# A change to a kernel

A Trainium2 kernel in Tile. Each change is traced through the code before it is run; then its result is given, and at the end why.

## The kernel

This version passes the check below. Lines that stand in the diff are not repeated here, as marked.

~~~python
from contextlib import ExitStack
import concourse.bass as bass
import concourse.tile as tile
from concourse import mybir
from concourse.bass import ts
from concourse.masks import make_identity
from concourse._compat import with_exitstack
F32 = mybir.dt.float32
AF = mybir.ActivationFunctionType
ALU = mybir.AluOpType
AX = mybir.AxisListType
PSUM = bass.MemoryType.PSUM
DRAM = bass.MemoryType.DRAM
P = 128
NS = 16
DR = 16
DCONV = 4
NE = 7
TOPK = 3
EPS = 1e-5
NG = 2
I32 = mybir.dt.int32
CW, CB, DTB, DD, AL = 0, 4, 5, 6, 7
NPAR = 7 + NS
@with_exitstack
def gated_ssm_moe(
    ctx: ExitStack,
    tc: tile.TileContext,
    x: bass.AP,
    ctxT: bass.AP,
    g: bass.AP,
    in_wT: bass.AP,
    par: bass.AP,
    x_wT: bass.AP,
    dt_wT: bass.AP,
    w1: bass.AP,
    wg: bass.AP,
    w2: bass.AP,
    ws1: bass.AP,
    wsg: bass.AP,
    ws2: bass.AP,
    gate_w: bass.AP,
    gate_bb: bass.AP,
    out: bass.AP,
):
    nc = tc.nc
    B, L, D = x.shape
    NC = D // P
    NK = ctxT.shape[1] // P
    NX = DR + 2 * NS
    NFULL = L * TOPK // P + 1
    NSLOT = (L * TOPK + NE * (P - 1)) // P
    const = ctx.enter_context(tc.tile_pool(name="const", bufs=1))
    one = ctx.enter_context(tc.tile_pool(name="one", bufs=1))
    two = ctx.enter_context(tc.tile_pool(name="two", bufs=2))
    store = ctx.enter_context(tc.tile_pool(name="store", bufs=1, space=DRAM))
    wpool = ctx.enter_context(tc.tile_pool(name="weights", bufs=2))
    small = ctx.enter_context(tc.tile_pool(name="small", bufs=2))
    dram = ctx.enter_context(tc.tile_pool(name="dram", bufs=2, space=DRAM))
    ps_h = ctx.enter_context(tc.tile_pool(name="ps_h", bufs=1, space=PSUM))
    ps_o = ctx.enter_context(tc.tile_pool(name="ps_o", bufs=1, space=PSUM))
# ... lines 62 to 69 stand in the diff
    nc.sync.dma_start(x_w, x_wT.rearrange("(c p) k -> p c k", p=P))
    dt_w = const.tile([DR, D], F32, tag="dt_w", name="dt_w")
# ... lines 72 to 83 stand in the diff
        nc.gpsimd.memset(tie[:, e, 0:e], 1.0)
    before = const.tile([P, P], F32, tag="before", name="before")
    nc.gpsimd.memset(before, 1.0)
    nc.gpsimd.affine_select(
        before, before, pattern=[[1, P]], compare_op=ALU.is_gt, fill=0.0, base=0, channel_multiplier=-1
    )
    every = const.tile([P, P], F32, tag="every", name="every")
    nc.gpsimd.memset(every, 1.0)
    full_at = const.tile([P, NC], F32, tag="full_at", name="full_at")
    nc.gpsimd.iota(full_at, pattern=[[P, NC]], base=0, channel_multiplier=0,
                   allow_small_or_imprecise_dtypes=True)
    slot_no = const.tile([P, NSLOT], F32, tag="slot_no", name="slot_no")
    nc.gpsimd.iota(slot_no, pattern=[[1, NSLOT]], base=0, channel_multiplier=0,
                   allow_small_or_imprecise_dtypes=True)
# ... lines 98 to 271 stand in the diff
        bj = bp.unsqueeze(2).to_broadcast(full)
        be = bp.unsqueeze(3).to_broadcast(full)
        nc.vector.tensor_tensor(gt, bj, be, ALU.is_gt)
        nc.vector.tensor_tensor(eq, bj, be, ALU.is_equal)
        nc.vector.tensor_tensor(eq, eq, tie.unsqueeze(1).to_broadcast(full), ALU.mult)
# ... lines 277 to 296 stand in the diff
        nc.vector.tensor_tensor(
            filled,
            off[:, NC, :].unsqueeze(2).to_broadcast([P, NE, NC]),
            full_at.unsqueeze(1).to_broadcast([P, NE, NC]),
            ALU.is_gt,
        )
        tiles = tile_("tiles", [NE])
        nc.vector.tensor_reduce(tiles, filled, AX.X, ALU.add)
        upto = tile_("upto", [NE])
        nc.vector.tensor_tensor_scan(upto, every[:, 0:NE], tiles, 0.0, ALU.mult, ALU.add)
        nc.vector.tensor_tensor(tiles, upto, tiles, ALU.subtract)
        pos = tile_("pos", [NC, NE])
        nc.vector.tensor_tensor(pos, pc[:, 0], off[:, 0:NC, :], ALU.add)
# ... lines 310 to 333 stand in the diff
            slot_no.unsqueeze(2).to_broadcast([P, NSLOT, NE]),
            upto.unsqueeze(1).to_broadcast([P, NSLOT, NE]),
            ALU.is_ge,
        )
        expert = tile_("expert", [NSLOT])
        nc.vector.tensor_reduce(expert, past, AX.X, ALU.add)
# ... lines 340 to 473 stand in the diff
    import concourse.tile as _tile
    from concourse import mybir as _mybir
    from concourse.bass_utils import run_bass_kernel_spmd as _run
    a = {k: _np.asarray(v) for k, v in inputs.items()}
    pre = "L0_xattn_"
    nch = a[pre + "D"].shape[0]
    col = lambda v: v.reshape(nch, -1)
    par = _np.concatenate(
        [col(a[pre + k]) for k in ("conv_w", "conv_b", "dt_proj_b", "D", "A_log")], axis=1
    )
    par = par.reshape(nch // P, P, NPAR).transpose(1, 0, 2)
    f = "L0_ffn_"
    ins = [
        ("x", a["x"]),
        ("ctxT", a["ctx_1024"].transpose(0, 2, 1)),
        ("g", _np.stack([a["g_xattn"], a["g_ffn"]], axis=1)),
        ("in_wT", a[pre + "in_proj_w"].T),
        ("par", par),
        ("x_wT", a[pre + "x_proj_w"].T),
        ("dt_wT", a[pre + "dt_proj_w"].T),
        ("w1", a[f + "W1"]), ("wg", a[f + "Wg"]), ("w2", a[f + "W2"]),
        ("ws1", a[f + "Ws1"]), ("wsg", a[f + "Wsg"]), ("ws2", a[f + "Ws2"]),
        ("gate_w", a[f + "gate_w"]),
        ("gate_bb", _np.concatenate([a[f + "gate_b"], a[f + "biases"]])[None, :]),
    ]
    nc = _bacc.Bacc("TRN2", target_bir_lowering=False, num_devices=1)
    arrays, args = {}, []
    for name, v in ins:
        v = _np.ascontiguousarray(v)
        arrays[f"in_{name}_dram"] = v
        args.append(
            nc.dram_tensor(f"in_{name}_dram", v.shape, _mybir.dt.from_np(v.dtype), kind="ExternalInput").ap()
        )
    args.append(nc.dram_tensor("out_0_dram", a["x"].shape, _mybir.dt.float32, kind="ExternalOutput").ap())
    with _tile.TileContext(nc) as tc:
        gated_ssm_moe(tc, *args)
    r = _run(nc, [arrays], core_ids=[0])
    return r.results[0]["out_0_dram"]
~~~

## The check

Each version is built for the chip and then run in the instruction-level simulator with its race detector on. The run must end, and the outputs must be finite and agree with the reference within bounds. A version can fail by a data race, a semaphore race, a deadlock, NaN or inf, wrong values, a read of memory that it has not written, or a refusal by the build. The simulator fills memory that was never written with NaN and refuses most reads of bytes that still belong to an earlier tile. Tile gives a tile its slot at its first write; tiles of one tag take their slots in the order in which the code first writes them, while other ready work may be reordered; a deadlock over slots is found when the kernel is built.

## Change 1, to the kernel above

~~~diff
--- before.py
+++ after.py
@@ -62,8 +62,18 @@
     ps_t = ctx.enter_context(tc.tile_pool(name="ps_t", bufs=2, space=PSUM))
     ps_s = ctx.enter_context(tc.tile_pool(name="ps_s", bufs=1, space=PSUM))
     ps_a = ctx.enter_context(tc.tile_pool(name="ps_a", bufs=2, space=PSUM))
+    ctx.enter_context(tc.manual_schedule())
     in_w = const.tile([P, NK, D], F32, tag="in_w", name="in_w")
     nc.sync.dma_start(in_w, in_wT.rearrange("(k p) e -> p k e", p=P))
+    def load_ctx(b):
+        cT = one.tile([P, NK, L], F32, tag="cT", name=f"cT_{b}")
+        nc.sync.dma_start(cT, ctxT[b].rearrange("(k p) l -> p k l", p=P))
+        return cT
+    def load_x(b):
+        xx = two.tile([P, NC, D], F32, tag="xx", name=f"xx_{b}")
+        nc.sync.dma_start(xx, x[b].rearrange("(c p) d -> p c d", p=P))
+        return xx
+    ctxs, xxs = {0: load_ctx(0)}, {}
     pr = const.tile([P, NC, NPAR], F32, tag="pr", name="pr")
     nc.sync.dma_start(pr, par)
     x_w = const.tile([P, NC, NX], F32, tag="x_w", name="x_w")
@@ -72,12 +82,17 @@
     nc.sync.dma_start(dt_w, dt_wT)
     gs = const.tile([P, 2], F32, tag="gs", name="gs")
     nc.sync.dma_start(gs, g.to_broadcast([P, 2]))
+    xxs[0] = load_x(0)
     gw = const.tile([P, NC, NE], F32, tag="gw", name="gw")
-    gbb = const.tile([P, 2, NE], F32, tag="gbb", name="gbb")
+    nc.sync.dma_start(gw, gate_w.rearrange("(c p) e -> p c e", p=P))
+    gb = const.tile([NE, 1], F32, tag="gb", name="gb")
+    nc.sync.dma_start(gb, gate_bb[:, 0:NE].rearrange("o e -> e o"))
+    bias = const.tile([P, NE], F32, tag="bias", name="bias")
+    nc.sync.dma_start(bias, gate_bb[:, NE : 2 * NE].to_broadcast([P, NE]))
+    mhalf = const.tile([P, NC], F32, tag="mhalf", name="mhalf")
+    nc.gpsimd.memset(mhalf, -0.5)
     ident = const.tile([P, P], F32, tag="ident", name="ident")
     make_identity(nc, ident)
-    mhalf = const.tile([P, NC], F32, tag="mhalf", name="mhalf")
-    nc.gpsimd.memset(mhalf, -0.5)
     tie = const.tile([P, NE, NE], F32, tag="tie", name="tie")
     nc.gpsimd.memset(tie, 0.0)
     for e in range(1, NE):
@@ -98,174 +113,192 @@
     choice = const.tile([P, TOPK], F32, tag="choice", name="choice")
     nc.gpsimd.iota(choice, pattern=[[1, TOPK]], base=0, channel_multiplier=0,
                    allow_small_or_imprecise_dtypes=True)
-    xs = store.tile([NSLOT * P, D], F32, tag="xs", name="xs")
+    xs = [store.tile([NSLOT * P, D], F32, tag=f"xs{k}", name=f"xs{k}") for k in range(2)]
     ys = store.tile([NSLOT * P, D], F32, tag="ys", name="ys")
     empty = two.tile([P, D], F32, tag="xn", bufs=NC, name="empty")
     nc.gpsimd.memset(empty, 0.0)
-    nc.scalar.dma_start(
-        xs.rearrange("(i p) d -> p i d", p=P), empty.unsqueeze(1).to_broadcast([P, NSLOT, D])
-    )
-    nc.scalar.dma_start(
-        ys[NFULL * P :, :].rearrange("(i p) d -> p i d", p=P),
-        empty.unsqueeze(1).to_broadcast([P, NSLOT - NFULL, D]),
-    )
+    def clear():
+        for dst, n in ((xs[0], 0), (ys, NFULL), (xs[1], 0)):
+            nc.sync.dma_start(
+                dst[n * P :, :].rearrange("(i p) d -> p i d", p=P),
+                empty.unsqueeze(1).to_broadcast([P, NSLOT - n, D]),
+            )
     tg = const.tile([P, 2], F32, tag="tg", name="tg")
     nc.scalar.activation(tg, gs, AF.Tanh)
     a_neg = const.tile([P, NC, NS], F32, tag="a_neg", name="a_neg")
     nc.scalar.activation(a_neg, pr[:, :, AL : AL + NS], AF.Exp)
-    nc.vector.tensor_scalar(a_neg, a_neg, -1.0, None, ALU.mult)
-    def norm_stats(xx, what):
-        st = small.tile([P, NC, 6], F32, tag="st", name=f"st_{what}")
-        mv = small.tile([P, NC, 2], F32, tag=f"mv{what[0]}", name=f"mv_{what}")
-        for c in range(NC):
-            nc.vector.bn_stats(st[:, c, :], xx[:, c, :])
-            nc.vector.bn_aggr(mv[:, c, :], st[:, c, :])
+    def stats(st, mv, xx, c):
+        nc.vector.bn_stats(st[:, c, :], xx[:, c, :])
+        nc.vector.bn_aggr(mv[:, c, :], st[:, c, :])
+    def row_scale(mv, what):
         ve = small.tile([P, NC], F32, tag="ve", name=f"ve_{what}")
         nc.vector.tensor_scalar(ve, mv[:, :, 1], EPS, None, ALU.add)
         rstd = small.tile([P, NC], F32, tag=f"rstd{what[0]}", name=f"rstd_{what}")
         nc.gpsimd.tensor_tensor(rstd, ve, mhalf, ALU.pow)
-        return mv, rstd
-    def load(b):
-        cT = one.tile([P, NK, L], F32, tag="cT", name=f"cT_{b}")
-        nc.sync.dma_start(cT, ctxT[b].rearrange("(k p) l -> p k l", p=P))
-        xx = two.tile([P, NC, D], F32, tag="xx", name=f"xx_{b}")
-        nc.sync.dma_start(xx, x[b].rearrange("(c p) d -> p c d", p=P))
-        return cT, xx
-    def ssm(b, cT, xx, done):
-        mv, rstd = norm_stats(xx, f"z_{b}")
-        nmr = small.tile([P, NC], F32, tag="nmr", name=f"nmr_{b}")
+        nmr = small.tile([P, NC], F32, tag=f"nmr{what[0]}", name=f"nmr_{what}")
         nc.vector.scalar_tensor_tensor(nmr, mv[:, :, 0], -1.0, rstd, ALU.mult, ALU.mult)
+        return rstd, nmr
+    state = {}
+    def pre(b):
+        cT = ctxs.pop(b)
         u = one.tile([P, NC, L], F32, tag="u", name=f"u_{b}")
+        xcs = []
+        def silu(c):
+            nc.scalar.activation(u[:, c, :], xcs[c], AF.Silu)
         for c in range(NC):
-            pin = ps_s.tile([P, L], F32, tag="s", name=f"pin_{b}_{c}")
+            pin = spare(f"pin_{b}_{c}")
             for k in range(NK):
                 nc.tensor.matmul(pin, in_w[:, k, ts(c, P)], cT[:, k, :], start=(k == 0), stop=(k == NK - 1))
-            xp = two.tile([P, L + DCONV - 1], F32, tag="xp", name=f"xp_{b}_{c}")
-            nc.gpsimd.memset(xp[:, 0 : DCONV - 1], 0.0)
-            nc.scalar.copy(xp[:, DCONV - 1 :], pin)
             xc = two.tile([P, L], F32, tag="t", bufs=3, name=f"xc_{b}_{c}")
+            xcs.append(xc)
             last = CW + DCONV - 1
-            nc.vector.tensor_scalar(
-                xc, xp[:, DCONV - 1 :], pr[:, c, last : last + 1], pr[:, c, CB : CB + 1], ALU.mult, ALU.add
+            nc.scalar.activation(
+                xc, pin, AF.Identity, bias=pr[:, c, CB : CB + 1], scale=pr[:, c, last : last + 1]
             )
-            for k in range(DCONV - 1):
+            for k in range(1, DCONV):
                 nc.vector.scalar_tensor_tensor(
-                    xc, xp[:, k : k + L], pr[:, c, CW + k : CW + k + 1], xc, ALU.mult, ALU.add
+                    xc[:, k:], pin[:, 0 : L - k], pr[:, c, last - k : last - k + 1], xc[:, k:],
+                    ALU.mult, ALU.add,
                 )
-            nc.scalar.activation(u[:, c, :], xc, AF.Silu)
-            yield
-        pxd = ps_s.tile([P, L], F32, tag="s", name=f"pxd_{b}")
+            if c > 0:
+                silu(c - 1)
+            yield 2.3
+        silu(NC - 1)
+        pxd = spare(f"pxd_{b}")
         for c in range(NC):
             nc.tensor.matmul(pxd[:NX, :], x_w[:, c, :], u[:, c, :], start=(c == 0), stop=(c == NC - 1))
         xd = one.tile([NX, L], F32, tag="xd", name=f"xd_{b}")
         nc.scalar.copy(xd, pxd[:NX, :])
         rows = dram.tile([2, NS, L], F32, tag="rows", name=f"rows_{b}")
         nc.sync.dma_start(rows.rearrange("k n l -> (k n) l"), xd[DR:NX, :])
+        bcs = {0: load_bc(b, rows, 0), NG: load_bc(b, rows, NG)}
+        yield 2.0
         delta = one.tile([P, NC, L], F32, tag="delta", name=f"delta_{b}")
         y = one.tile([P, NC, L], F32, tag="y", name=f"y_{b}")
         z = [two.tile([P, NG, L], F32, tag="h", name=f"z_{b}_{i}") for i in range(NC // NG)]
         for c in range(NC):
-            pdt = ps_s.tile([P, L], F32, tag="s", name=f"pdt_{b}_{c}")
+            pdt = spare(f"pdt_{b}_{c}")
             nc.tensor.matmul(pdt, dt_w[:, ts(c, P)], xd[0:DR, :], start=True, stop=True)
-            nc.vector.tensor_scalar(delta[:, c, :], pdt, pr[:, c, DTB : DTB + 1], None, ALU.add)
-            zc = z[c // NG][:, c % NG, :]
-            nc.vector.scalar_tensor_tensor(zc, delta[:, c, :], -1.0, delta[:, c, :], ALU.mult, ALU.min)
-            nc.scalar.activation(zc, zc, AF.Exp)
-        yield
+            dtb = pr[:, c, DTB : DTB + 1]
+            nc.scalar.activation(z[c // NG][:, c % NG, :], pdt, AF.Abs, bias=dtb)
+            nc.scalar.activation(delta[:, c, :], pdt, AF.Relu, bias=dtb)
+            yield 1.0
+        for i in range(NC // NG):
+            nc.scalar.activation(z[i], z[i], AF.Exp, scale=-1.0)
+        yield 1.5
         for i in range(NC // NG):
             nc.scalar.activation(y[:, i * NG : (i + 1) * NG, :], z[i], AF.Ln, bias=1.0)
+        yield 1.0
         for c in range(NC):
             zc = z[c // NG][:, c % NG, :]
             wm = two.tile([P, L], F32, tag="t", bufs=3, name=f"wm_{b}_{c}")
-            nc.vector.tensor_scalar(wm, zc, 1.0, -1.0, ALU.add, ALU.add)
-            nc.vector.tensor_tensor(wm, zc, wm, ALU.subtract)
-            nc.vector.tensor_tensor(wm, wm, y[:, c, :], ALU.add)
-            nc.vector.scalar_tensor_tensor(delta[:, c, :], delta[:, c, :], 0.0, wm, ALU.max, ALU.add)
-            nc.vector.tensor_scalar(y[:, c, :], u[:, c, :], pr[:, c, DD : DD + 1], None, ALU.mult)
+            nc.vector.tensor_scalar(wm, zc, 1.0, None, ALU.add)
+            nc.vector.scalar_tensor_tensor(wm, wm, 1.0, zc, ALU.subtract, ALU.subtract)
+            nc.vector.tensor_tensor(wm, y[:, c, :], wm, ALU.subtract)
+            nc.vector.tensor_tensor(delta[:, c, :], delta[:, c, :], wm, ALU.add)
+            nc.scalar.activation(y[:, c, :], u[:, c, :], AF.Copy, scale=pr[:, c, DD : DD + 1])
             nc.vector.tensor_tensor(u[:, c, :], u[:, c, :], delta[:, c, :], ALU.mult)
-            yield
-        before_it = None
-        def in_turn(inst):
-            nonlocal before_it
-            if before_it is not None:
-                tc.add_manual_dep(
-                    inst.ins, before_it.ins.name,
-                    mybir.DependencyInfo(mybir.DependencyClass.NoSync, mybir.DependencyReason.DATA),
-                )
-            before_it = inst
+            yield 3.0
+        state[b] = u, delta, y, rows, bcs
+    def load_bc(b, rows, g0):
+        bc = two.tile([P, 2, NG, L], F32, tag="bc", name=f"bc_{b}_{g0}")
+        nc.sync.dma_start(bc, rows[:, g0 : g0 + NG, :].partition_broadcast(P))
+        return bc
+    def loop(b):
+        u, delta, y, rows, bcs = state[b]
+        szs, gates = [], []
         for g0 in range(0, NS, NG):
-            bc = two.tile([P, 2, NG, L], F32, tag="bc", name=f"bc_{b}_{g0}")
-            nc.sync.dma_start(bc, rows[:, g0 : g0 + NG, :].partition_broadcast(P))
+            bc = bcs.pop(g0)
             for c in range(NC):
                 who = f"{b}_{g0}_{c}"
                 h = two.tile([P, NG, L], F32, tag="h", name=f"h_{who}")
                 nc.gpsimd.tensor_tensor(
                     h, bc[:, 0], u[:, c, :].unsqueeze(1).to_broadcast([P, NG, L]), ALU.mult
                 )
+                if g0 + NG == NS and c > 0:
+                    gates.append((y[:, c - 1, :], szs[c - 1]))
+                    nc.gpsimd.tensor_tensor(y[:, c - 1, :], y[:, c - 1, :], szs[c - 1], ALU.mult)
                 for j in range(NG):
                     da = ps_a.tile([P, L], F32, tag="da", name=f"da_{who}_{j}")
                     nc.scalar.activation(
                         da, delta[:, c, :], AF.Exp, scale=a_neg[:, c, g0 + j : g0 + j + 1]
                     )
-                    in_turn(nc.vector.tensor_tensor_scan(h[:, j, :], da, h[:, j, :], 0.0, ALU.mult, ALU.add))
-                in_turn(nc.vector.tensor_tensor(h, h, bc[:, 1], ALU.mult))
+                    nc.vector.tensor_tensor_scan(h[:, j, :], da, h[:, j, :], 0.0, ALU.mult, ALU.add)
+                nc.vector.tensor_tensor(h, h, bc[:, 1], ALU.mult)
                 for j in range(NG):
-                    in_turn(nc.vector.tensor_tensor(y[:, c, :], y[:, c, :], h[:, j, :], ALU.add))
-                yield
-        for c in range(NC):
-            sz = two.tile([P, L], F32, tag="t", bufs=3, name=f"sz_{b}_{c}")
-            nc.scalar.activation(
-                sz, xx[:, c, :], AF.Silu, bias=nmr[:, c : c + 1], scale=rstd[:, c : c + 1]
-            )
-            nc.gpsimd.tensor_tensor(y[:, c, :], y[:, c, :], sz, ALU.mult)
-        yield
+                    nc.vector.tensor_tensor(y[:, c, :], y[:, c, :], h[:, j, :], ALU.add)
+                yield 5.0
+                if g0 == 8 and c == 0 and b + 1 < B:
+                    ctxs[b + 1] = load_ctx(b + 1)
+                if g0 == 10:
+                    if c == 0:
+                        st = small.tile([P, NC, 6], F32, tag="st", name=f"st_z_{b}")
+                        mv = small.tile([P, NC, 2], F32, tag="mvz", name=f"mv_z_{b}")
+                    stats(st, mv, xxs[b], c)
+                    if c == NC - 1:
+                        rstd, nmr = row_scale(mv, f"z_{b}")
+                if g0 == 12 and c == NC - 1:
+                    for k in range(NC):
+                        sz = two.tile([P, L], F32, tag="xn", bufs=NC, name=f"sz_{b}_{k}")
+                        szs.append(sz)
+                        nc.scalar.activation(
+                            sz, xxs[b][:, k, :], AF.Silu, bias=nmr[:, k : k + 1], scale=rstd[:, k : k + 1]
+                        )
+            if g0 + 2 * NG < NS:
+                bcs[g0 + 2 * NG] = load_bc(b, rows, g0 + 2 * NG)
+        nc.gpsimd.tensor_tensor(y[:, NC - 1, :], y[:, NC - 1, :], szs[NC - 1], ALU.mult)
+        state[b] = y
+    def post(b):
+        y, xx = state.pop(b), xxs[b]
+        st = small.tile([P, NC, 6], F32, tag="st", name=f"st_f_{b}")
+        mv = small.tile([P, NC, 2], F32, tag="mvf", name=f"mv_f_{b}")
         for t in range(NC):
-            pt = ps_s.tile([P, D], F32, tag="s", name=f"pt_{b}_{t}")
+            pt = spare(f"pt_{b}_{t}")
             for c in range(NC):
                 nc.tensor.transpose(pt[:, ts(c, P)], y[:, c, ts(t, P)], ident)
             nc.vector.scalar_tensor_tensor(xx[:, t, :], pt, tg[:, 0:1], xx[:, t, :], ALU.mult, ALU.add)
-        yield
-        mv2, rstd2 = norm_stats(xx, f"f_{b}")
+            stats(st, mv, xx, t)
+            yield 2.0
+        rstd, nmr = row_scale(mv, f"f_{b}")
         xnT = one.tile([P, NC, L], F32, tag="xnT", name=f"xnT_{b}")
         xns = []
         for t in range(NC):
             xn = two.tile([P, D], F32, tag="xn", bufs=NC, name=f"xn_{b}_{t}")
             xns.append(xn)
-            nc.vector.tensor_scalar(
-                xn, xx[:, t, :], mv2[:, t, 0:1], rstd2[:, t : t + 1], ALU.subtract, ALU.mult
+            nc.scalar.activation(
+                xn, xx[:, t, :], AF.Identity, bias=nmr[:, t : t + 1], scale=rstd[:, t : t + 1]
             )
-            pn = ps_s.tile([P, NC, P], F32, tag="s", name=f"pn_{b}_{t}")
+            pn = spare(f"pn_{b}_{t}").rearrange("p (c q) -> p c q", c=NC)
             for c in range(NC):
                 nc.tensor.transpose(pn[:, c, :], xn[:, ts(c, P)], ident)
             nc.scalar.copy(xnT[:, :, ts(t, P)], pn)
-            yield
-        done.append((xx, xnT, xns))
-    STEPS = 3 * NC + 1 + NC * NS // NG + 2
-    def route(b, xnT):
-        pg = ps_s.tile([P, NC, NE], F32, tag="s", name=f"pg_{b}")
+            yield 2.0
+        pl = spare(f"pl_{b}")
+        for c in range(NC):
+            nc.tensor.matmul(pl[:NE, :], gw[:, c, :], xnT[:, c, :], start=(c == 0), stop=(c == NC - 1))
+        lg = two.tile([P, L], F32, tag="t", bufs=3, name=f"lg_{b}")
+        nc.scalar.activation(lg[:NE, :], pl[:NE, :], AF.Identity, bias=gb)
+        yield 4.0
+        pg = spare(f"pg_{b}")[:, 0 : NC * NE].rearrange("p (t e) -> p t e", t=NC)
         for t in range(NC):
-            for c in range(NC):
-                nc.tensor.matmul(
-                    pg[:, t, :], xnT[:, c, ts(t, P)], gw[:, c, :], start=(c == 0), stop=(c == NC - 1)
-                )
+            nc.tensor.transpose(pg[:, t, :], lg[:NE, ts(t, P)], ident[:NE, :NE])
         def tile_(name, shape):
             return small.tile([P, *shape], F32, tag=name, name=f"{name}_{b}")
         def over_t(ap):
             return ap.unsqueeze(1).to_broadcast([P, NC, NE])
         def over_e(ap):
             return ap.unsqueeze(2).to_broadcast([P, NC, NE])
+        s = tile_("s", [NC])
+        nc.vector.tensor_reduce(s, pg, AX.X, ALU.max)
         pb = tile_("pb", [NC, NE])
-        nc.vector.tensor_tensor(pb, pg, over_t(gbb[:, 0, :]), ALU.add)
-        s = tile_("s", [NC])
-        nc.vector.tensor_reduce(s, pb, AX.X, ALU.max)
-        nc.vector.tensor_tensor(pb, pb, over_e(s), ALU.subtract)
+        nc.vector.tensor_tensor(pb, pg, over_e(s), ALU.subtract)
         nc.scalar.activation(pb, pb, AF.Exp)
         s2 = tile_("s2", [NC])
         nc.vector.tensor_reduce(s2, pb, AX.X, ALU.add)
         nc.vector.reciprocal(s2, s2)
         nc.vector.tensor_tensor(pb, pb, over_e(s2), ALU.mult)
         bp = tile_("bp", [NC, NE])
-        nc.vector.tensor_tensor(bp, pb, over_t(gbb[:, 1, :]), ALU.add)
+        nc.vector.tensor_tensor(bp, pb, over_t(bias), ALU.add)
         gt = tile_("gt", [NC, NE, NE])
         eq = tile_("eq", [NC, NE, NE])
         full = [P, NC, NE, NE]
@@ -277,20 +310,34 @@
         nc.vector.tensor_tensor(gt, gt, eq, ALU.add)
         rank = tile_("rank", [NC, NE])
         nc.vector.tensor_reduce(rank, gt, AX.X, ALU.add)
+        sel = tile_("sel", [NC, NE])
+        nc.vector.tensor_scalar(sel, rank, TOPK - 0.5, None, ALU.is_lt)
+        pc = spare(f"pc_{b}")[:, 0 : 2 * NC * NE].rearrange("p (k t e) -> p k t e", k=2, t=NC)
+        nc.tensor.matmul(pc[:, 0], before, sel, start=True, stop=True)
+        nc.tensor.matmul(pc[:, 1], every, sel, start=True, stop=True)
         we = tile_("we", [NC, NE])
-        nc.vector.scalar_tensor_tensor(we, rank, TOPK - 0.5, pb, ALU.is_lt, ALU.mult)
+        nc.vector.tensor_tensor(we, sel, pb, ALU.mult)
         s3 = tile_("s3", [NC])
         nc.vector.tensor_reduce(s3, we, AX.X, ALU.add)
         nc.vector.reciprocal(s3, s3)
         nc.vector.tensor_scalar(s3, s3, tg[:, 1:2], None, ALU.mult)
         nc.vector.tensor_tensor(we, we, over_e(s3), ALU.mult)
-        sel = tile_("sel", [NC, NE])
-        nc.vector.tensor_scalar(sel, rank, TOPK - 0.5, None, ALU.is_lt)
-        pc = ps_s.tile([P, 2, NC, NE], F32, tag="s", name=f"pc_{b}")
-        nc.tensor.matmul(pc[:, 0], before, sel, start=True, stop=True)
-        nc.tensor.matmul(pc[:, 1], every, sel, start=True, stop=True)
+        chosen = [P, NC, TOPK, NE]
+        eqk = tile_("eqk", [NC, TOPK, NE])
+        for t in range(NC):
+            nc.vector.tensor_tensor(
+                eqk[:, t],
+                rank[:, t, :].unsqueeze(1).to_broadcast([P, TOPK, NE]),
+                choice.unsqueeze(2).to_broadcast([P, TOPK, NE]),
+                ALU.is_equal,
+            )
+        pk = tile_("pk", [NC, TOPK, NE])
+        nc.vector.tensor_tensor(pk, eqk, we.unsqueeze(2).to_broadcast(chosen), ALU.mult)
+        wk = tile_("wk", [NC, TOPK])
+        nc.vector.tensor_reduce(wk, pk, AX.X, ALU.add)
         off = tile_("off", [NC + 1, NE])
         nc.vector.memset(off[:, 0, :], 0.0)
+        yield 7.0
         for t in range(NC):
             nc.vector.tensor_tensor(off[:, t + 1, :], off[:, t, :], pc[:, 1, t, :], ALU.add)
         filled = tile_("filled", [NE, NC])
@@ -310,24 +357,20 @@
         nc.vector.scalar_tensor_tensor(
             pos, tiles.unsqueeze(1).to_broadcast([P, NC, NE]), float(P), pos, ALU.mult, ALU.add
         )
-        chosen = [P, NC, TOPK, NE]
-        eqk = tile_("eqk", [NC, TOPK, NE])
-        for t in range(NC):
-            nc.vector.tensor_tensor(
-                eqk[:, t],
-                rank[:, t, :].unsqueeze(1).to_broadcast([P, TOPK, NE]),
-                choice.unsqueeze(2).to_broadcast([P, TOPK, NE]),
-                ALU.is_equal,
-            )
         pk = tile_("pk", [NC, TOPK, NE])
         nc.vector.tensor_tensor(pk, eqk, pos.unsqueeze(2).to_broadcast(chosen), ALU.mult)
         posk = tile_("posk", [NC, TOPK])
         nc.vector.tensor_reduce(posk, pk, AX.X, ALU.add)
         place = small.tile([P, NC, TOPK], I32, tag="place", name=f"place_{b}")
         nc.vector.tensor_copy(place, posk)
-        nc.vector.tensor_tensor(pk, eqk, we.unsqueeze(2).to_broadcast(chosen), ALU.mult)
-        wk = tile_("wk", [NC, TOPK])
-        nc.vector.tensor_reduce(wk, pk, AX.X, ALU.add)
+        for t in range(NC):
+            for k in range(TOPK):
+                put = nc.gpsimd.indirect_dma_start(
+                    xs[b % 2], bass.IndirectOffsetOnAxis(ap=place[:, t, k : k + 1], axis=0), xns[t], None
+                )
+                if APART:
+                    tc.declare_no_dep(put.ins, group=f"put_{b}", reason="places are all different")
+                    tc.add_to_no_dep_group(f"put_{b}", put.ins)
         past = tile_("past", [NSLOT, NE])
         nc.vector.tensor_tensor(
             past,
@@ -340,134 +383,266 @@
         table = small.tile([P, NSLOT + 1], I32, tag="table", name=f"table_{b}")
         nc.vector.tensor_scalar(table[:, 0:NSLOT], expert, NE - 1.0, None, ALU.min)
         nc.vector.tensor_copy(table[:, NSLOT : NSLOT + 1], upto[:, NE - 1 : NE])
-        return place, wk, table
-    def gather_tokens(b, xns, place):
-        for t in range(NC):
-            for k in range(TOPK):
-                nc.gpsimd.indirect_dma_start(
-                    xs, bass.IndirectOffsetOnAxis(ap=place[:, t, k : k + 1], axis=0), xns[t], None
-                )
-    def load_expert(what, s1, sg, s2):
-        got = []
-        for tag, src in (("w1", s1), ("wg", sg), ("w2", s2)):
-            t = wpool.tile([P, NC, D], F32, tag=tag, name=f"{tag}_{what}")
-            nc.sync.dma_start(t, src)
-            got.append(t)
-        return got
-    def shared(b, xnT, xx, tick):
-        t1, tgw, t2 = load_expert(f"s{b}", *(w.rearrange("(c p) h -> p c h", p=P) for w in (ws1, wsg, ws2)))
-        hT = one.tile([P, NC, L], F32, tag="hTs", name=f"hTs_{b}")
-        for hc in range(NC):
-            p1 = ps_h.tile([P, L], F32, tag="p1", name=f"p1s_{b}_{hc}")
-            for c in range(NC):
-                nc.tensor.matmul(p1, t1[:, c, ts(hc, P)], xnT[:, c, :], start=(c == 0), stop=(c == NC - 1))
-            p2 = ps_h.tile([P, L], F32, tag="p2", name=f"p2s_{b}_{hc}")
-            for c in range(NC):
-                nc.tensor.matmul(p2, tgw[:, c, ts(hc, P)], xnT[:, c, :], start=(c == 0), stop=(c == NC - 1))
-            sg = two.tile([P, L], F32, tag="sg", name=f"sgs_{b}_{hc}")
-            nc.scalar.activation(sg, p1, AF.Silu)
-            nc.vector.tensor_tensor(hT[:, hc, :], sg, p2, ALU.mult)
-            tick()
-        for t in range(NC):
-            po = ps_o.tile([P, D], F32, tag="po", name=f"pos_{b}_{t}")
-            for hc in range(NC):
-                nc.tensor.matmul(po, hT[:, hc, ts(t, P)], t2[:, hc, :], start=(hc == 0), stop=(hc == NC - 1))
-            nc.vector.scalar_tensor_tensor(xx[:, t, :], po, tg[:, 1:2], xx[:, t, :], ALU.mult, ALU.add)
-    def turned(src, what):
-        pt = ps_t.tile([P, NC, P], F32, tag="pt", name=f"pt_{what}")
-        for c in range(NC):
-            nc.tensor.transpose(pt[:, c, :], src[:, ts(c, P)], ident)
-        t = two.tile([P, NC, P], F32, tag="turned", bufs=4, name=f"turned_{what}")
-        nc.scalar.copy(t, pt)
-        return t
-    def tile_in(b, i, table):
-        what = f"{b}_{i}"
+        yield 4.0
+        ready[b] = xnT, place, wk, table
+    ready = {}
+    front = True
+    n_spare = 0
+    def spare(name):
+        nonlocal n_spare
+        n_spare += 1
+        if front:
+            pool, tag = ((ps_s, "s"), (ps_h, "p1"), (ps_t, "pt"), (ps_h, "p2"), (ps_t, "pt"), (ps_o, "po"))[n_spare % 6]
+            return pool.tile([P, L], F32, tag=tag, name=name)
+        return ps_s.tile([P, L], F32, tag="s", name=name)
+    class Weights:
+        def __init__(self, what, src):
+            self.what, self.src, self.t = what, src, {}
+        def load(self, k):
+            t = wpool.tile([P, NC, D], F32, tag=f"w{k}", name=f"w{k}_{self.what}")
+            nc.sync.dma_start(t, self.src(k))
+            self.t[k] = t
+    def shared_weights(b):
+        return Weights(f"s{b}", lambda k: (ws1, wsg, ws2)[k].rearrange("(c p) h -> p c h", p=P))
+    def tile_weights(b, i, table):
         e = nc.values_load(
             table[0:1, i : i + 1], engines=[mybir.EngineType.SP], min_val=0, max_val=NE - 1,
             skip_runtime_bounds_check_because="a count of comparisons, cut off at NE - 1",
         )
-        xt = two.tile([P, D], F32, tag="xt", name=f"xt_{what}")
-        nc.sync.dma_start(xt, xs[ts(i, P), :])
-        t1, tgw, t2 = load_expert(
-            what, *(w[bass.ds(e, 1)].rearrange("o (c p) h -> p (o c) h", p=P) for w in (w1, wg, w2))
+        return Weights(
+            f"{b}_{i}", lambda k: (w1, wg, w2)[k][bass.ds(e, 1)].rearrange("o (c p) h -> p (o c) h", p=P)
         )
-        xT = turned(xt, f"x_{what}")
-        p1 = ps_h.tile([P, D], F32, tag="p1", name=f"p1_{what}")
+    def turn(src, what):
+        pt = ps_t.tile([P, NC, P], F32, tag="pt", name=f"pt_{what}")
         for c in range(NC):
-            nc.tensor.matmul(p1, xT[:, c, :], t1[:, c, :], start=(c == 0), stop=(c == NC - 1))
-        p2 = ps_h.tile([P, D], F32, tag="p2", name=f"p2_{what}")
+            nc.tensor.transpose(pt[:, c, :], src[:, ts(c, P)], ident)
+        return pt
+    def turned(pt, what):
+        t = two.tile([P, NC, P], F32, tag="turned", bufs=3, name=f"turned_{what}")
+        nc.scalar.copy(t, pt)
+        return t
+    def mm(pool, tag, name, lhs, rhs):
+        p = pool.tile([P, D], F32, tag=tag, name=name)
         for c in range(NC):
-            nc.tensor.matmul(p2, xT[:, c, :], tgw[:, c, :], start=(c == 0), stop=(c == NC - 1))
-        h = two.tile([P, D], F32, tag="sg", name=f"sg_{what}")
-        nc.scalar.activation(h, p1, AF.Silu)
-        nc.vector.tensor_tensor(h, h, p2, ALU.mult)
-        return b, i, h, t2
-    def tile_out(b, i, h, t2):
-        what = f"{b}_{i}"
-        hT = turned(h, f"h_{what}")
-        po = ps_o.tile([P, D], F32, tag="po", name=f"po_{what}")
-        for c in range(NC):
-            nc.tensor.matmul(po, hT[:, c, :], t2[:, c, :], start=(c == 0), stop=(c == NC - 1))
-        yo = two.tile([P, D], F32, tag="yo", name=f"yo_{what}")
-        nc.scalar.copy(yo, po)
-        nc.sync.dma_start(ys[ts(i, P), :], yo)
+            nc.tensor.matmul(p, lhs(c), rhs(c), start=(c == 0), stop=(c == NC - 1))
+        return p
+    def rows_in(b, i):
+        xt = two.tile([P, D], F32, tag="xt", name=f"xt_{b}_{i}")
+        nc.sync.dma_start(xt, xs[b % 2][ts(i, P), :])
+        return xt
     def rest(b, i, table, n):
         with tc.If(n > i):
-            tile_out(*tile_in(b, i, table))
+            what = f"{b}_{i}"
+            w = tile_weights(b, i, table)
+            for k in range(3):
+                w.load(k)
+            xT = turned(turn(rows_in(b, i), f"x_{what}"), f"x_{what}")
+            p1 = mm(ps_h, "p1", f"p1_{what}", lambda c: xT[:, c, :], lambda c: w.t[0][:, c, :])
+            p2 = mm(ps_h, "p2", f"p2_{what}", lambda c: xT[:, c, :], lambda c: w.t[1][:, c, :])
+            h = two.tile([P, D], F32, tag="sg", name=f"h_{what}")
+            nc.scalar.activation(h, p1, AF.Silu)
+            nc.vector.tensor_tensor(h, h, p2, ALU.mult)
+            hT = turned(turn(h, f"h_{what}"), f"h_{what}")
+            po = mm(ps_o, "po", f"po_{what}", lambda c: hT[:, c, :], lambda c: w.t[2][:, c, :])
+            yo = two.tile([P, D], F32, tag="yo", name=f"yo_{what}")
+            nc.scalar.copy(yo, po)
+            nc.sync.dma_start(ys[ts(i, P), :], yo)
             if i + 1 < NSLOT:
                 rest(b, i + 1, table, n)
     def combine(b, xx, place, wk):
+        behind = None
+        def add(t, k, got):
+            nc.vector.scalar_tensor_tensor(
+                xx[:, t, :], got, wk[:, t, k : k + 1], xx[:, t, :], ALU.mult, ALU.add
+            )
+            if k == TOPK - 1:
+                nc.sync.dma_start(out[b, ts(t, P), :], xx[:, t, :])
+        behind = []
         for t in range(NC):
             for k in range(TOPK):
                 got = two.tile([P, D], F32, tag="got", bufs=3, name=f"got_{b}_{t}_{k}")
                 nc.gpsimd.indirect_dma_start(
                     got, None, ys, bass.IndirectOffsetOnAxis(ap=place[:, t, k : k + 1], axis=0)
                 )
-                nc.vector.scalar_tensor_tensor(
-                    xx[:, t, :], got, wk[:, t, k : k + 1], xx[:, t, :], ALU.mult, ALU.add
-                )
-            nc.sync.dma_start(out[b, ts(t, P), :], xx[:, t, :])
-    TICKS = NC + NFULL - 1
-    cT, xx = load(0)
-    nc.sync.dma_start(gw, gate_w.rearrange("(c p) e -> p c e", p=P))
-    nc.sync.dma_start(gbb.rearrange("p k e -> p (k e)"), gate_bb.to_broadcast([P, 2 * NE]))
-    done = []
-    for _ in ssm(0, cT, xx, done):
-        pass
-    left = None
-    for b in range(B):
-        xx, xnT, xns = done.pop()
-        place, wk, table = route(b, xnT)
-        gather_tokens(b, xns, place)
-        if left is not None:
-            combine(*left)
-        following, ticks, taken = iter(()), 0, 0
-        if b + 1 < B:
-            following = ssm(b + 1, *load(b + 1), done)
-        def tick():
-            nonlocal ticks, taken
-            ticks += 1
-            while taken * TICKS < ticks * STEPS:
-                taken += 1
-                next(following, None)
-        shared(b, xnT, xx, tick)
-        pending = None
-        for i in range(NFULL):
-            got = tile_in(b, i, table)
-            if pending is not None:
-                tile_out(*pending)
-            pending = got
-            tick()
-        tile_out(*pending)
-        for _ in following:
-            pass
+                behind.append((t, k, got))
+                if len(behind) == 3:
+                    add(*behind.pop(0))
+                    yield
+        for a in behind:
+            add(*a)
+        yield
+    SLOT = 3.5
+    def experts(b, left):
+        xnT, place, wk, table = ready.pop(b)
+        xx = xxs[b]
+        ws = held.pop(b)
         n = nc.values_load(
             table[0:1, NSLOT : NSLOT + 1], min_val=0, max_val=NSLOT,
             skip_runtime_bounds_check_because="no more tiles than NSLOT can be in use",
         )
+        W = {-1: ws, 0: tile_weights(b, 0, table)}
+        for k in range(3):
+            W[0].load(k)
+        hTs = one.tile([P, NC, L], F32, tag="hTs", name=f"hTs_{b}")
+        xt, xT, hs, hT = {}, {}, {}, {}
+        prev = left if left is not None else iter(())
+        def others():
+            return 0.75 if next(prev, 0) is None else 0.0
+        def gate(p1, p2, what):
+            pass
+        def sgs(hc, p1):
+            sg = two.tile([P, L], F32, tag="sg", name=f"sgs_{b}_{hc}")
+            nc.scalar.activation(sg, p1, AF.Silu)
+            return sg
+        p2, sg = None, None
+        for hc in range(NC):
+            p1 = mm(ps_h, "p1", f"p1s_{b}_{hc}", lambda c: ws.t[0][:, c, ts(hc, P)], lambda c: xnT[:, c, :])
+            if p2 is not None:
+                nc.vector.tensor_tensor(hTs[:, hc - 1, :], sg, p2, ALU.mult)
+            yield SLOT, 0.7 + others()
+            sg = sgs(hc, p1)
+            p2 = mm(ps_h, "p2", f"p2s_{b}_{hc}", lambda c: ws.t[1][:, c, ts(hc, P)], lambda c: xnT[:, c, :])
+            yield SLOT, others()
+        W[1] = tile_weights(b, 1, table)
+        W[1].load(0)
+        W[1].load(1)
+        xt[0], xt[1] = rows_in(b, 0), rows_in(b, 1)
+        nc.vector.tensor_tensor(hTs[:, NC - 1, :], sg, p2, ALU.mult)
+        def second(t):
+            pos = mm(ps_o, "po", f"pos_{b}_{t}", lambda c: hTs[:, c, ts(t, P)], lambda c: ws.t[2][:, c, :])
+            if t == NC - 1:
+                W[1].load(2)
+            return pos
+        def sum_up(t, pos):
+            nc.vector.scalar_tensor_tensor(xx[:, t, :], pos, tg[:, 1:2], xx[:, t, :], ALU.mult, ALU.add)
+        pos = {}
+        pt = turn(xt[0], f"x_{b}_0")
+        ptx, pth, po = {}, {}, {}
+        xT[0] = turned(pt, f"x_{b}_0")
+        last_tile = NFULL - 1
+        for i in range(NFULL + 1):
+            real = i <= last_tile
+            if real:
+                what = f"{b}_{i}"
+                p1 = mm(ps_h, "p1", f"p1_{what}", lambda c: xT[i][:, c, :], lambda c: W[i].t[0][:, c, :])
+            if i - 2 in po:
+                yo = two.tile([P, D], F32, tag="yo", name=f"yo_{b}_{i - 2}")
+                nc.scalar.copy(yo, po.pop(i - 2))
+                nc.sync.dma_start(ys[ts(i - 2, P), :], yo)
+            if real and 2 <= i + 1 <= last_tile:
+                W[i + 1].load(2)
+            if i in (0, 1):
+                yield SLOT, others()
+                if i == 1:
+                    sum_up(1, pos[1])
+                pos[2 * i] = second(2 * i)
+            if real:
+                yield SLOT, others()
+            if real:
+                h = two.tile([P, D], F32, tag="sg", name=f"h_{what}")
+                nc.scalar.activation(h, p1, AF.Silu)
+                hs[i] = h
+                if i + 2 <= last_tile:
+                    W[i + 2] = tile_weights(b, i + 2, table)
+                    W[i + 2].load(0)
+            if i - 1 in hs:
+                pth[i - 1] = turn(hs.pop(i - 1), f"h_{b}_{i - 1}")
+            if i in (0, 1):
+                sum_up(2 * i, pos[2 * i])
+            if real:
+                p2 = mm(ps_h, "p2", f"p2_{what}", lambda c: xT[i][:, c, :], lambda c: W[i].t[1][:, c, :])
+                yield SLOT + 0.6, 0.2 + others()
+            if i - 1 in pth:
+                hT[i - 1] = turned(pth.pop(i - 1), f"h_{b}_{i - 1}")
+            if real:
+                nc.vector.tensor_tensor(hs[i], hs[i], p2, ALU.mult)
+                if i + 2 <= last_tile:
+                    W[i + 2].load(1)
+            if i + 1 <= last_tile:
+                pt = turn(xt.pop(i + 1), f"x_{b}_{i + 1}")
+                xT[i + 1] = turned(pt, f"x_{b}_{i + 1}")
+                if i + 2 <= last_tile:
+                    xt[i + 2] = rows_in(b, i + 2)
+            if i == 0:
+                pos[1] = second(1)
+            if i == 1:
+                pos[3] = second(3)
+                yield SLOT, others()
+                sum_up(3, pos[3])
+            if i - 1 in hT:
+                po[i - 1] = mm(
+                    ps_o, "po", f"po_{b}_{i - 1}", lambda c: hT[i - 1][:, c, :], lambda c: W[i - 1].t[2][:, c, :]
+                )
+            yield SLOT + 0.6, 0.7 + others()
+            if i == last_tile and b + 1 < B:
+                held[b + 1] = shared_weights(b + 1)
+                for k in range(2):
+                    held[b + 1].load(k)
+        i = last_tile
+        yo = two.tile([P, D], F32, tag="yo", name=f"yo_{b}_{i}")
+        nc.scalar.copy(yo, po.pop(i))
+        nc.sync.dma_start(ys[ts(i, P), :], yo)
+        if b + 1 < B:
+            held[b + 1].load(2)
+        for _ in prev:
+            pass
         rest(b, NFULL, table, n)
-        left = b, xx, place, wk
-    combine(*left)
+        if b + 2 < B:
+            xxs[b + 2] = load_x(b + 2)
+        lefts[b] = combine(b, xx, place, wk)
+    held, lefts = {}, {}
+    def ssm_line():
+        nonlocal clear
+        yield from pre(0)
+        clear()
+        held[0] = shared_weights(0)
+        for k in range(3):
+            held[0].load(k)
+        xxs[1] = load_x(1)
+        for b in range(B):
+            yield from loop(b)
+            a, z = post(b), pre(b + 1) if b + 1 < B else iter(())
+            while True:
+                d = next(a, None)
+                if d is None:
+                    break
+                yield d
+                d = next(z, None) if AHEAD else None
+                if d is not None:
+                    yield d
+            yield None
+            for d in z:
+                yield d
+    AHEAD = True
+    APART = True
+    line = ssm_line()
+    tV = tP = 0.0
+    def advance_ssm():
+        nonlocal tV
+        d = next(line, 0)
+        if d:
+            tV += d
+        return d
+    while advance_ssm() is not None:
+        pass
+    left = None
+    for b in range(B):
+        front = False
+        tP = max(tP, tV)
+        for pe, dve in experts(b, left):
+            tP += pe
+            tV += dve
+            while tV < tP:
+                d = advance_ssm()
+                if d is None:
+                    break
+                if d == 0:
+                    break
+        while b + 1 < B and b + 1 not in ready:
+            advance_ssm()
+        left = lefts.pop(b)
+    for _ in left:
+        pass
 def kernel(**inputs):
     import numpy as _np
     import concourse.bacc as _bacc
~~~

### Trace

1. The hunks in order.
- Pools: adds `tc.manual_schedule()`, `load_ctx` (tag `cT`, 1 buffer) and `load_x` (tag `xx`, 2 buffers), and an early load of `cT_0`.
- Constants: `gbb` becomes `gb` [7,1] and `bias` [128,7]; `mhalf` moves; `xx_0` and `gw` load earlier.
- Clearing and SSM: two `xs` stores and `clear()`; the `a_neg` lines change; `ssm` is split into `pre`, `loop` and `post`, with conv read from PSUM, a new softplus and no `xp`. PSUM tiles come from `spare`.
- Routing: logits are formed as [7,512] and transposed; `sel`, `pc`, `eqk` and `wk` move; scatters are declared independent.
- Experts: a generator with `Weights`, tags `w0` to `w2` (2 buffers each), `p1`, `p2`, `po`, `pt`, `turned` (3), `xt`, `sg`; `combine` becomes a lazy generator; a time-driven driver interleaves everything.

2. Sizes. The code equates token tiles and channel tiles, so D = L = 512 and NC = 4. NFULL = 1536//128 + 1 = 13, NSLOT = 2425//128 = 18. B is not printed; `load_x(1)` needs at least 2. PSUM holds p1, p2, po, two pt, s and two da: 8 banks. SBUF loses `xp` (2 × 2060 bytes) and one `turned` buffer (2048 bytes) against small additions.

3. Constants. `gb` is written by DMA before `lg` reads it as a [7,1] bias on `lg[:NE]`; `bias` is written before `bp`. `mhalf` is still set to -0.5 before `row_scale` reads it. These operands have writers.

4. Decay coefficients. Before: `a_neg = Exp(A_log)`, then `nc.vector.tensor_scalar(a_neg, a_neg, -1.0, None, ALU.mult)`. The diff deletes that second line. Is the sign put back elsewhere? The only later use is `nc.scalar.activation(da, delta[:, c, :], AF.Exp, scale=a_neg[:, c, g0 + j : g0 + j + 1])`, with no minus, and `par` still passes `A_log` unchanged on the host. The sign can then only come from `delta`.

5. Sign of `delta`. `z = Abs(pdt + dtb)`, `delta = Relu(pdt + dtb)`, `z = Exp(-z)`, `y = Ln(z + 1)`. Then wm = 1 + z, wm = (wm - 1) - z, wm = y - wm, and `delta += wm`. This is max(v,0) + ln(1+exp(-|v|)) plus a rounding correction: ordinary softplus, positive. The multiplication `u *= delta` also needs it positive.
So `da = exp(+delta * exp(A_log))`, greater than 1 wherever the correct kernel had a decay below 1.

6. The scan by hand. `tensor_tensor_scan(h, da, h, 0.0, mult, add)` forms h[l] = da[l]·h[l-1] + delta·u·B over 512 steps. With v near 0, delta is about 0.69; with A = 1 the factor is 2 per step. After 128 steps growth is about 2^128, the top of fp32; 512 steps pass far beyond it. With state coefficient 16 even delta = 0.02 gives an exponent of 164 over the row, against about 88 for fp32. The scan reaches inf, `h * bc[:, 1]` keeps it, and sums over states with opposite signs give NaN. The magnitude of the drawn `A_log` and `dt_proj_b` is not printed, but only very small products would stay finite, and those would still be wrong.

7. Conv. The first tap is `pin * w[last] + CB`; trips k = 1, 2, 3 add `pin[:, 0:L-k] * w[last-k]` to `xc[:, k:]`. This equals the padded form, and VectorE has just one PSUM tensor input. `silu(c-1)` follows the next conv, so two `t` tiles live in three slots.

8. `y`, `u` and spare banks across batches. Post steps 1 to 4 read `y_b`; pre's `Ln` into `y_{b+1}` is its step 11. `u_b` ends in `loop(b)`. `pc` lives across post step 10, and the pre step there is the `Exp` step (4 conv, 1 pxd, 4 pdt, then Exp), which takes no spare bank, so tag `s` is not requested while `pc` is live.

9. Weight slots. Does `W[2].load(2)` at i = 1 jam? Slots hold `ws.t[2]` and `W[0].t[2]`, both still wanted. SP waits for `second(3)`. PE needs W1's first two weights and `xt[2]`, all issued on SP earlier, so it reaches `second(3)`. `W[1].load(2)` then takes the slot freed by `po[0]`. From i = 2, `W[i+1].load(2)` waits for `po[i-1]`, whose inputs also precede it on SP. A `bc` load issued behind such a wait is first used four SSM steps (about 20 units) later, beyond the roughly 15-unit window. No cycle appears.

10. `ys` reuse. `combine(b-1)` has issued all 12 gathers after ten `next` calls. Experts give 8 calls in the shared loop and 4 in i = 0, while `ys` is first overwritten at i = 2. The gathers come first in the code, so Tile's order protects them.

11. `xx` reuse. `xxs[b + 2] = load_x(b + 2)` precedes the body of lazy `combine(b)`, which still reads `xx_b` and stores it through SP. If B is 3 or more, the SP load wants the slot of `xx_b`, whose last reader is an SP store queued behind it: a cycle. With B = 2 the guard `if b + 2 < B` never fires. The printed lines do not fix B, so this is conditional.

12. Scatter and expert ends. Places differ by construction, and `xs[b % 2]` is cleared before the first scatter. The internals of `declare_no_dep` are not printed. On the tail, i = 13 handles `hs[12]` and `po[12]`, and the remaining `If` tiles each find one free slot per weight tag beside `held[b+1]`.

13. Weighing. The lost minus sign holds on every schedule and from batch 0: positive exponents drive a 512-step recurrence past fp32. The `xx` slot cycle would be met earlier, at build, but only for B above 2. Finite wrong values are the alternative if the drawn steps are tiny. The forecast is inf, then NaN, in the scan.

Verdict before the run: it produces NaN or inf (chance of passing: 4 in 100).

### Result

The version deadlocked.

~~~text
DeadlockException: Deadlock detected!
Tile w0_0_13_2067 (needed by I-2063, BassTileConditionalBlock from kernel.py::434) is waiting for a slot of tag 'w0' of pool 'weights' (bufs=2); only 1 of that tag's slots is held (by w0_s1_2022), but this control-flow block can't start until as many are free as its body uses.
If the tiles on a line above must be live at the same time, raise bufs= for their tag or give some of them another tag.
  line 683, in kernel: with _tile.TileContext(nc) as tc:
~~~

## Trying a fix

The message names `w0_0_13`, the first weight tile of `rest(0, 13, ...)`; tag `w0` has bufs=2, and `w0_s1` holds 1. `rest` nests tiles 13 to 17 in one block, so five `w0` tiles pass through both slots, and both must be free at entry. At `i == last_tile` change 1 issues `held[b + 1].load(k)`, whose readers come only in `experts(b + 1)`, behind the block. Tags `w1` and `w2` repeat the slip. The loads can follow `rest`; a larger bufs would rest on how the block counts its need. Two further faults would be hidden: step 4's lost sign on `a_neg`, and step 11's `load_x(b + 2)` ahead of `combine(b)`, which needs B above 2. Restoring the negation and loading inside `combine` after its last store cures both.

~~~diff
--- before.py
+++ after.py
@@ -128,4 +128,5 @@
     a_neg = const.tile([P, NC, NS], F32, tag="a_neg", name="a_neg")
     nc.scalar.activation(a_neg, pr[:, :, AL : AL + NS], AF.Exp)
+    nc.vector.tensor_scalar(a_neg, a_neg, -1.0, None, ALU.mult)
     def stats(st, mv, xx, c):
         nc.vector.bn_stats(st[:, c, :], xx[:, c, :])
@@ -471,4 +472,6 @@
         for a in behind:
             add(*a)
+        if b + 2 < B:
+            xxs[b + 2] = load_x(b + 2)
         yield
     SLOT = 3.5
@@ -575,19 +578,15 @@
                 )
             yield SLOT + 0.6, 0.7 + others()
-            if i == last_tile and b + 1 < B:
-                held[b + 1] = shared_weights(b + 1)
-                for k in range(2):
-                    held[b + 1].load(k)
         i = last_tile
         yo = two.tile([P, D], F32, tag="yo", name=f"yo_{b}_{i}")
         nc.scalar.copy(yo, po.pop(i))
         nc.sync.dma_start(ys[ts(i, P), :], yo)
-        if b + 1 < B:
-            held[b + 1].load(2)
         for _ in prev:
             pass
         rest(b, NFULL, table, n)
-        if b + 2 < B:
-            xxs[b + 2] = load_x(b + 2)
+        if b + 1 < B:
+            held[b + 1] = shared_weights(b + 1)
+            for k in range(3):
+                held[b + 1].load(k)
         lefts[b] = combine(b, xx, place, wk)
     held, lefts = {}, {}
~~~

At entry to the block every earlier `w0`, `w1` and `w2` tile has its last reader in front of it, so both slots come free. No space is added. The scan's factors fall below 1 again. For B above 2 the new `load_x` comes at the eleventh advance of `combine`, well before `loop` reaches g0 == 10. What remains is another slot cycle among the interleaved lines, or a race around the scatters declared independent; both look less likely than a pass. Chance of passing: 77 in 100.

The patched version passed the check.

The pass confirms that moving the shared-weight loads behind `rest` cures the slot deadlock; the patched version was not run on a chip. It gives up the overlap of these loads with the last tile and the conditional tiles. The negation of `a_neg` and the moved `load_x(b + 2)` were not tested alone; with B not printed, the latter may never have been exercised.

## Why change 1 failed

The rule that decides the case is in the message's clause on control-flow blocks, together with the way that Tile schedules an `If`: everything inside is one discrete unit, so its demand for slots is settled at entry, and a tile that is read behind the block cannot give its slot back before it. Before the change, `shared` loaded its weights in the next batch, after `rest`, so no weight tile was held across the block.

On a chip. The build stops while the instructions are being ordered, so no program exists and nothing reaches a chip.

The trace in hindsight. Step 12 went wrong: "the remaining `If` tiles each find one free slot per weight tag beside `held[b+1]`". It let the nested tiles take slots one after another, as in straight code, where the block's total demand had to be checked.

Steps 4 to 6 found a line that is really missing, and the patched version restores it, but step 13 ranked it first. A build stop precedes any value, so inf or NaN was not seen in a run. Step 11's cycle was not seen either: the batch that `w0_s1` names shows at least two batches, and the cycle needs a third. The patched version places `load_x(b + 2)` behind the last adds and stores of `combine`, so it lacks that order.

To carry over. When a change holds a pool tile across a Tile `If`, count the slots of that tag used by the whole body, nested blocks included, against those left free when the block must start.
